# A change to a kernel

A Trainium2 kernel in raw Bass. Each change is traced through the code before it is run; then its result is given, and at the end why.

## The inputs

From the reference program:

~~~python
kernel_name = 'mk_early_fusion_embed_d4_tok_img768_r4_b00562'
~~~

The reference program's inputs, by name, type and shape:

~~~text
x: float32 [16, 3, 84, 84]
x_txt: int32 [16, 77]
L0_tok_conv_w: float32 [192, 3, 16, 16]
L0_tok_conv_b: float32 [192]
L0_tok_pos_table: float32 [1024, 192]
L0_txt_token_embeddings: float32 [50257, 192]
L0_attn_position_embeds: float32 [511, 192]
L0_attn_Wq: float32 [4, 48, 192]
L0_attn_Wk: float32 [4, 48, 192]
L0_attn_bk: float32 [768]
L0_attn_Wv: float32 [4, 48, 48]
L0_attn_bv: float32 [192]
L0_attn_r_kernel: float32 [192, 12, 64]
L0_attn_r_w_bias: float32 [12, 64]
L0_attn_r_r_bias: float32 [12, 64]
L0_attn_Wo: float32 [192, 192]
L0_attn_bo: float32 [192]
L0_attn_gamma: float32 [192]
L0_attn_beta: float32 [192]
L0_ffn_slots: float32 [64, 192]
L0_ffn_scale: float32 [64]
L0_ffn_fc1_weight: float32 [64, 192, 768]
L0_ffn_fc1_bias: float32 [64, 768]
L0_ffn_fc2_weight: float32 [64, 768, 192]
L0_ffn_fc2_bias: float32 [64, 192]
L0_ffn_norm_weight: float32 [192]
L1_attn_ln1_g: float32 [192]
L1_attn_ln1_b: float32 [192]
L1_attn_in_proj_w: float32 [192, 768]
L1_attn_conv_w: float32 [384, 4]
L1_attn_conv_b: float32 [384]
L1_attn_out_proj_w: float32 [384, 192]
L1_attn_ln2_g: float32 [192]
L1_attn_ln2_b: float32 [192]
L1_attn_qkv_w: float32 [192, 576]
L1_attn_qkv_b: float32 [576]
L1_attn_attn_proj_w: float32 [192, 192]
L1_attn_attn_proj_b: float32 [192]
L1_attn_ln3_g: float32 [192]
L1_attn_ln3_b: float32 [192]
L1_attn_ffn1_w: float32 [192, 768]
L1_attn_ffn1_b: float32 [768]
L1_attn_ffn2_w: float32 [768, 192]
L1_attn_ffn2_b: float32 [192]
L1_ffn_router_w: float32 [8, 192]
L1_ffn_w1: float32 [8, 512, 192]
L1_ffn_w2: float32 [8, 192, 512]
L2_attn_w_q: float32 [192, 768]
L2_attn_w_k: float32 [192, 768]
L2_attn_w_v: float32 [192, 768]
L2_attn_w_o: float32 [768, 192]
L2_attn_b_o: float32 [192]
L2_ffn_in_weight: float32 [768, 192]
L2_ffn_in_bias: float32 [768]
L2_ffn_out_weight: float32 [768, 192]
L3_attn_W_qkv: float32 [192, 576]
L3_attn_b_qkv: float32 [576]
L3_ffn_router_w: float32 [8, 192]
L3_ffn_w1: float32 [8, 192, 768]
L3_ffn_b1: float32 [8, 768]
L3_ffn_w2: float32 [8, 768, 192]
L3_ffn_b2: float32 [8, 192]
~~~

## The kernel

This version passes the check below. Parts that the changes do not touch are left out, as marked.

~~~python
from contextlib import ExitStack, contextmanager
import numpy as np
import concourse.bass as bass
from concourse import mybir
F32 = mybir.dt.float32
I32 = mybir.dt.int32
ACT = mybir.ActivationFunctionType
ALU = mybir.AluOpType
AX = mybir.AxisListType
NB = 16
T = 102
NPATCH = 25
D = 192
KD = 96
GB = 4
NG = NB // GB
TG = GB * T
HEADS = 12
HPU = 3
UPB = HEADS // HPU
TU = HPU * T
FF = 768
FT = FF // 128
NSLOT = 64
NE = 8
I1 = 512
INNER = 384
CT3 = INNER // 128
KCONV = 4
RING = 4
# ... lines 31 to 33 left out
EPS = 1e-5
# ... lines 35 to 37 left out
W1_LOADS = 6 + 8 + 8
W2_LOADS = 8 + 7
SBANKS, TBANKS, OBANKS, XBANKS, FBANKS = (0, 1), (2, 3), (4, 5), (6, 7), (2, 3, 6, 7)
class Count:
# ... lines 42 to 46 left out
        self.turns_of_banks = {}
    def now(self, name):
        n = self.total.get(name, 0) + self.turn.get(name, 0)
        per = self.per.get(name, 0)
        return n + self.i * per if self.i is not None and per else n
    def one(self, name, by=1):
        self.turn[name] = self.turn.get(name, 0) + by
        return by
    def take(self, name, by=1):
        self.one(name, by)
        return self.now(name)
    def bank(self, banks):
        n = self.turns_of_banks.get(banks, 0)
        self.turns_of_banks[banks] = n + 1
        return banks[n % len(banks)]
    def _settle(self, times):
        for name, n in self.turn.items():
            self.total[name] = self.total.get(name, 0) + n * times
        self.turn, self.per, self.turns_of_banks = {}, {}, {}
        self.i = None
    @contextmanager
    def loop(self, engine, times):
        self._settle(1)
        key = (self.who, self.loops)
        self.loops += 1
        self.per = dict(self.notes.get(key, {}))
        with engine.Fori(0, times) as i:
            self.i = i
            yield i
            self.notes[key] = dict(self.turn)
        self._settle(times)
def build(nc, t, out, scratch, flat, notes):
    ctx = ExitStack()
    with ctx:
        def sb(name, shape, dt=F32):
            return ctx.enter_context(nc.sbuf_tensor(name, shape, dt))
        sem = {}
# ... lines 84 to 86 left out
        H = sb("H", [T, NB, D])
        XN = sb("XN", [T, GB, D])
        X1 = sb("X1", [T, GB, D])
        XT = sb("XT", [KD, 2, TG])
# ... lines 91 to 97 left out
        HT = sb("HT", [128, FT, TG])
        W1 = [sb(f"W1_{r}", [KD, 2, FF]) for r in range(RING)]
        W2 = [sb(f"W2_{r}", [128, FT, D]) for r in range(RING)]
# ... lines 101 to 106 stand in the diff
        LG4, CW, DW = per_slot(PT[0]), per_slot(PB[1]), per_slot(PT[1])
# ... lines 108 to 124 left out
        LG = sb("LG", [T, NB, NE])
# ... lines 126 to 145 left out
        wq0, wk0, wv0 = a0(KD, 2, 384), a0(KD, 2, 384), a0(KD, 2, KD)
# ... lines 147 to 149 left out
        bv0, bo0, gamma0, beta0 = a0(T, D), a0(T, D), a0(T, D), a0(T, D)
        QR = a0(128, 6, TG)
        PR = a0(T, HEADS, NREL)
        POS = [a0(T, HEADS, T) for _ in range(2)]
# ... lines 154 to 159 left out
        fb1 = sb("fb1", [128, NSLOT, FT])
        fb2 = sb("fb2", [KD, 2, NSLOT])
        a1 = area()
        XALL = a1(KD, 2, NB * T)
        win1, wout1 = a1(KD, 2, 2 * INNER), a1(128, CT3, D)
        cw1, cb1 = a1(128, CT3, KCONV), a1(128, CT3)
        g1 = a1(KD, 3, 2)
        b1 = a1(KD, 3, 2)
        wqkv1, wqk1 = a1(KD, 2, 3 * D), a1(KD, 2, 2 * 384)
        bqk1, bv1 = a1(128, 6), a1(T, D)
        wp1, bp1 = a1(KD, 2, D), a1(T, D)
        wf1, bf1, wf2, bf2 = a1(KD, 2, FF), a1(128, FT), a1(128, FT, D), a1(T, D)
# ... lines 172 to 174 left out
        wq2, wk2, wv2 = a2(KD, 2, FF), a2(KD, 2, FF), a2(KD, 2, FF)
        wo2, bo2 = a2(128, 6, D), a2(T, D)
        wi2, bi2, wu2 = a2(KD, 2, FF), a2(128, FT), a2(128, FT, D)
        wqkv3, bqk3, bv3 = a2(KD, 2, 3 * D), a2(KD, 4), a2(T, D)
        decay = a2(T, T)
        rt3, bb1, bb2 = a2(KD, 2, NE), a2(128, NE, FT), a2(NE, D)
        psum = [ctx.enter_context(nc.psum_tensor(f"bank{k}", [128, 512], F32)) for k in range(8)]
# ... lines 182 to 185 left out
        signal("patches_loaded", "ids_loaded", "words_loaded", "w0_loaded", "w1_loaded", "w2_loaded",
               "slots_loaded",
               "constants_ready", "area_cleared", "w0_cleared", "padded",
# ... lines 189 to 195 stand in the diff
               "probs_in", "probs_ready",
# ... lines 197 to 214 left out
        def _(sp):
            at = Count("sp", notes)
            def load(dst, src, name):
                sp.dma_start(dst, src).then_inc(sem[name], at.one(name, 16))
# ... lines 219 to 237 left out
            for dst, name in ((SL, "slots"), (slS, "slot_scale"), (nw0, "norm_weight"), (fb1, "fc1_bias"),
                              (fb2, "fc2_bias"), (rt1, "router1")):
                load(dst if name == "slots" else dst[:], t[name], "slots_loaded")
# ... lines 241 to 252 stand in the diff
            with at.loop(sp, NG) as g:
                for bb in range(GB):
                    here = scratch[bass.ds(g * GB + bb, 1)].rearrange("o t n -> (o t) n")
                    sp.wait_ge(sem["pr_ready"], at.take("pr_ready"))
                    sp.dma_start(here, PR.rearrange("p h n -> p (h n)")
                                 ).then_inc(sem["pr_stored"], at.one("pr_stored", 16))
                    sp.wait_ge(sem["pr_stored"], at.now("pr_stored"))
                    if bb < 2:
                        sp.wait_ge(sem["pos_used"], at.now("pos_used"))
                    else:
                        sp.wait_ge(sem["pos_used"], at.take("pos_used"))
# ... lines 264 to 266 left out
# ... lines 267 to 277 stand in the diff
            with at.loop(sp, NG) as g:
                sp.wait_ge(sem["out_ready"], at.take("out_ready"))
                sp.dma_start(out[:, bass.ds(g * GB, GB), :], H[:, bass.ds(g * GB, GB), :]
                             ).then_inc(sem["out_stored"], at.one("out_stored", 16))
            sp.wait_ge(sem["out_stored"], 16 * NG)
        @block.gpsimd
        def _(pool):
            at = Count("pool", notes)
            def step(ins):
                ins.then_inc(sem["pool_step"], at.one("pool_step"))
                pool.wait_ge(sem["pool_step"], at.now("pool_step"))
# ... lines 289 to 308 left out
            def power(half, rows=T, width=GB):
                pool.wait_ge(sem["power_in"], at.take("power_in"))
# ... lines 311 to 373 stand in the diff
# ... lines 374 to 376 left out
            def step(ins):
                ins.then_inc(sem["vector_step"], at.one("vector_step"))
                dve.wait_ge(sem["vector_step"], at.now("vector_step"))
            def give(ins, name):
                ins.then_inc(sem[name], at.one(name))
            def full(k):
                dve.wait_ge(sem[f"bank_full{k}"], at.take(f"bank_full{k}"))
                return psum[k]
            def mark(name):
                n = at.bank(MARKS)
                give(dve.memset(marked[:, n:n + 1], 0.0), name)
            def free(ins, k):
                ins.then_inc(sem[f"bank_free{k}"], at.one(f"bank_free{k}"))
                dve.wait_ge(sem[f"bank_free{k}"], at.now(f"bank_free{k}"))
            def power(ins):
                give(ins, "power_in")
                dve.wait_ge(sem["power_out"], at.take("power_out"))
            def wide(ap, n):
                return ap.unsqueeze(2).to_broadcast([ap.shape[0], ap.shape[1], n])
            def layernorm(src, dst, eps=EPS, name=None):
                dve.sem_inc(sem["vector_passed"], 1)
                for bb in range(GB):
                    last = dve.bn_stats(ST[:, bb, :], src(bb))
                step(last)
                dve.sem_inc(sem["vector_passed"], 1)
                for bb in range(GB):
# ... lines 403 to 408 stand in the diff
                    give(last, name)
                    dve.wait_ge(sem[name], at.now(name))
                else:
# ... lines 412 to 417 stand in the diff
                k = at.bank(SBANKS)
                dve.wait_ge(sem["scores_ready"], at.take("scores_ready"))
# ... lines 420 to 422 left out
                if pos:
                    if unit == 0:
                        dve.wait_ge(sem[f"pos_loaded{bb % 2}"], at.take(f"pos_loaded{bb % 2}", 16))
                    ins = tt(p, scores, POS[bb % 2][:, HPU * unit:HPU * unit + HPU, :], ALU.add)
# ... lines 427 to 434 left out
                dve.wait_ge(sem["probs_in"], at.now("probs_in"))
# ... lines 436 to 442 left out
            def attention(dv, pos, finish):
                for s in range(STEPS):
                    if s < UNITS:
                        softmax_unit(s, pos)
                    if 0 <= s - 2 < UNITS:
                        norm_unit(s - 2, dv)
                    if last_of(s - 4) is not None:
                        bb = last_of(s - 4)
                        k = at.bank(OBANKS)
                        finish(bb, full(k)[0:T, 0:D], k)
# ... lines 453 to 466 left out
            def pairs(consume):
                for first in range(0, GB, 2):
                    k = at.bank(OBANKS)
                    o = full(k)
                    last = None
                    for bb in (first, first + 1):
                        last = consume(bb, o[0:T, (bb - first) * D:(bb - first + 1) * D])
                    free(last, k)
# ... lines 475 to 488 left out
            for first in range(0, NB, 2):
                k = at.bank(OBANKS)
                o = full(k)[0:NPATCH, 0:2 * D].rearrange("p (b d) -> p b d", b=2)
                for j in range(2):
# ... lines 493 to 511 stand in the diff
                dve.wait_ge(sem["yt_ready"], at.now("yt_ready"))
# ... lines 513 to 522 left out
                dve.wait_ge(sem["xn_ready"], at.now("xn_ready"))
# ... lines 524 to 534 left out
                give(dve.tensor_reduce(MX[:], LG4, AX.X, ALU.max), "slot_in")
                dve.wait_ge(sem["slot_in"], at.now("slot_in"))
                give(tt(CW, LG4, wide(MX[:], NSLOT), ALU.subtract), "probs_in")
                dve.wait_ge(sem["probs_in"], at.now("probs_in"))
                k = at.bank(SBANKS)
                dve.wait_ge(sem["scores_ready"], at.take("scores_ready"))
# ... lines 541 to 543 left out
                dve.wait_ge(sem["exp_ready"], at.take("exp_ready"))
# ... lines 545 to 547 left out
                dve.wait_ge(sem["exp_ready"], at.take("exp_ready"))
# ... lines 549 to 580 stand in the diff
                    y = HT[:, c, :].rearrange("p (b t) -> p b t", b=GB)
                    step(ts(y, src, cw1[:, c, 3:4], cb1[:, c:c + 1], ALU.mult, ALU.add))
                    for lag in (1, 2):
                        step(stt(y[:, :, lag:], src[:, :, :T - lag], cw1[:, c, 3 - lag:4 - lag],
                                 y[:, :, lag:], ALU.mult, ALU.add))
# ... lines 586 to 610 stand in the diff
                dve.wait_ge(sem["exp_ready"], at.take("exp_ready"))
# ... lines 612 to 630 left out
            def experts():
                for e in range(NE):
                    with at.loop(dve, NG) as g:
                        for bb0 in range(0, GB, 2):
                            k = at.bank(OBANKS)
                            o = full(k)
                            for j in range(2):
                                w = E1[1][:, bass.ds(g * GB + bb0 + j, 1), e]
                                hh = h_of(g)(bb0 + j)
# ... lines 640 to 646 stand in the diff
            k = at.bank(OBANKS)
# ... lines 648 to 654 left out
# ... lines 655 to 673 stand in the diff
# ... lines 674 to 677 left out
                k = at.bank(SBANKS)
# ... lines 679 to 686 stand in the diff
            mark("router_ready")
# ... lines 688 to 695 left out
        def _(act):
            at = Count("act", notes)
            activation = act.activation
            def give(ins, name):
                ins.then_inc(sem[name], at.one(name))
            def full(k):
                act.wait_ge(sem[f"bank_full{k}"], at.take(f"bank_full{k}"))
                return psum[k]
            def free(ins, k):
                give(ins, f"bank_free{k}")
            def mark(name):
                n = at.bank(MARKS)
                give(activation(amarked[:, n:n + 1], ident[0:1, 0:1], ACT.Copy), name)
# ... lines 709 to 723 left out
                act.wait_ge(sem["probs_in"], at.take("probs_in"))
# ... lines 725 to 773 left out
            with at.loop(act, NG) as g:
# ... lines 775 to 785 left out
                activation(YT[:, 0, :, bass.ds(g * GB, GB)], src[:, 0], ACT.Copy)
# ... lines 787 to 795 stand in the diff
                free(activation(Y2[b % 2], full(k)[0:NSLOT, 0:D], ACT.Copy), k)
            act.wait_ge(sem["w1_loaded"], 16 * W1_LOADS)
            act.wait_ge(sem["padded"], 1)
            with at.loop(act, NG) as g:
                turned(XT, g1[:, 0, :], b1[:, 0, :])
                for c in range(CT3):
                    k = at.bank(TBANKS)
# ... lines 803 to 814 stand in the diff
                with at.loop(act, NG) as g:
                    turned(XT)
                    mark("xt_ready")
# ... lines 818 to 822 left out
            act.wait_ge(sem["w2_loaded"], 16 * W2_LOADS)
            with at.loop(act, NG) as g:
# ... lines 825 to 829 left out
                attention(64, 0.125)
# ... lines 831 to 836 stand in the diff
                    free(activation((QT, KT)[dst // 2][0:KD, dst % 2, :], full(k)[0:KD, 0:TG], ACT.Identity,
                                    bias=bqk3[:, dst:dst + 1]), k)
# ... lines 839 to 848 left out
        def _(pe):
            at = Count("pe", notes)
            def claim(banks):
                k = at.bank(banks)
                pe.wait_ge(sem[f"bank_free{k}"], at.now(f"bank_full{k}") + 1)
                return k, psum[k]
            def filled(ins, k):
                ins.then_inc(sem[f"bank_full{k}"], at.one(f"bank_full{k}"))
                return k, at.now(f"bank_full{k}")
            def moved(*fillings):
                for k, n in fillings:
                    pe.wait_ge(sem[f"bank_free{k}"], n + 1)
# ... lines 861 to 867 stand in the diff
                    k, p = claim(XBANKS)
# ... lines 869 to 873 left out
# ... lines 874 to 879 stand in the diff
                return [(x[:, part, cols(bb)], w[:, part, n0:n1]) for part in range(w.shape[1])]
            def pairs(pieces):
                out = []
                for first in range(0, GB, 2):
                    k, p = claim(OBANKS)
                    for bb in (first, first + 1):
                        last = product(p[0:T, (bb - first) * D:(bb - first + 1) * D], pieces(bb))
                    out.append(filled(last, k))
                return out
# ... lines 889 to 918 left out
                        last.then_inc(sem["scores_ready"], at.one("scores_ready"))
                    if 0 <= s - 1 < UNITS:
                        pe.wait_ge(sem["probs_ready"], at.take("probs_ready"))
# ... lines 922 to 954 left out
            pe.wait_ge(sem["xn_ready"], at.take("xn_ready"))
            k, p = claim(XBANKS)
            for part in range(2):
# ... lines 958 to 963 stand in the diff
# ... lines 964 to 970 left out
            for p6 in range(6):
                k, p = claim(TBANKS)
                r_moved.append(filled(product(p[:, 0:NREL], [(rker[:, part, p6 * 128:(p6 + 1) * 128],
                                                              posT[:, part, :]) for part in range(2)]), k))
# ... lines 975 to 987 stand in the diff
                    for bb in (first, first + 1):
                        for part in range(2):
# ... lines 990 to 996 stand in the diff
# ... lines 997 to 1004 left out
            with at.loop(pe, NG) as g:
# ... lines 1006 to 1010 left out
                pe.wait_ge(sem["slot_in"], at.take("slot_in"))
# ... lines 1012 to 1016 left out
                last.then_inc(sem["scores_ready"], at.one("scores_ready"))
                pe.wait_ge(sem["slot_in"], at.take("slot_in"))
# ... lines 1019 to 1023 left out
                pe.wait_ge(sem["slot_in"], at.take("slot_in"))
# ... lines 1025 to 1034 left out
                                         start=True, stop=True)
# ... lines 1036 to 1069 stand in the diff
                if s < NB:
# ... lines 1071 to 1085 left out
            pe.wait_ge(sem["w1_loaded"], 16 * W1_LOADS)
            pe.wait_ge(sem["padded"], 1)
            with at.loop(pe, NG) as g:
                xt()
                for c in range(CT3):
                    k, p = claim(SBANKS)
                    filled(product(p[:, 0:TG], two(win1, c * 128, (c + 1) * 128)), k)
                    k, p = claim(TBANKS)
# ... lines 1094 to 1099 stand in the diff
                    k, p = claim(XBANKS)
                    qk.append(filled(product(p[:, 0:TG], two(wqk1, dst * 128, (dst + 1) * 128)), k))
# ... lines 1102 to 1107 stand in the diff
                with at.loop(pe, NG) as g:
                    xt()
                    k, p = claim(OBANKS)
                    for bb in range(GB):
                        last = product(p[0:T, bb * NE:(bb + 1) * NE], token_rows(XT, bb, w, 0, NE))
                    filled(last, k)
                    at.take("xt_copied")
                pe.wait_ge(sem["xt_copied"], at.now("xt_copied"))
            def experts(tiles):
                for e in range(NE):
                    r = e % RING
                    pe.wait_ge(sem[f"w1_loaded{r}"], at.take(f"w1_loaded{r}", 16))
                    pe.wait_ge(sem[f"w2_loaded{r}"], at.take(f"w2_loaded{r}", 16))
# ... lines 1121 to 1123 left out
            pe.wait_ge(sem["router_ready"], at.take("router_ready"))
# ... lines 1125 to 1128 left out
            pe.wait_ge(sem["w2_loaded"], 16 * W2_LOADS)
            with at.loop(pe, NG) as g:
                xt()
                qk = []
# ... lines 1133 to 1142 left out
                attention(64, 2, 64, wo2)
# ... lines 1144 to 1149 stand in the diff
                    k, p = claim(XBANKS)
# ... lines 1151 to 1174 left out
def laid_out(i):
# ... lines 1176 to 1187 left out
    qkv_b = a["L1_attn_qkv_b"]
# ... lines 1189 to 1194 stand in the diff
        "pos_rows": a["L0_tok_pos_table"][pos_ids], "conv_b": rows(a["L0_tok_conv_b"], NPATCH),
# ... lines 1196 to 1202 left out
        "slots": a["L0_ffn_slots"], "slot_scale": a["L0_ffn_scale"][:, None],
# ... lines 1204 to 1210 stand in the diff
        "conv1_b": per128(a["L1_attn_conv_b"]),
# ... lines 1212 to 1214 left out
# ... lines 1215 to 1227 stand in the diff
def program(nc, shapes, notes):
# ... lines 1229 to 1246 left out
~~~

## The check

Each version is built for the chip and then run in the instruction-level simulator with its race detector on. The run must end, and the outputs must be finite and agree with the reference within bounds. A version can fail by a data race, a semaphore race, a deadlock, NaN or inf, wrong values, a read of memory that it has not written, or a refusal by the build. The simulator fills memory that was never written with NaN and refuses most reads of bytes that still belong to an earlier tile.

## Change 1, to the kernel above

~~~diff
--- before.py
+++ after.py
@@ -101,6 +101,7 @@
         SLOTS = sb("SLOTS", [128, 2 * 2 * NSLOT * NB + NB * T])
         YT = SLOTS[0:KD, 0:2048].rearrange("p (k s b) -> p k s b", k=2, s=NSLOT)
         Y2T = SLOTS[0:KD, 2048:4096].rearrange("p (k s b) -> p k s b", k=2, s=NSLOT)
+        XA = SLOTS[0:T, 0:NB * D].rearrange("p (b d) -> p b d", b=NB)
         CT = SLOTS[0:NSLOT, 4096:4096 + NB * T].rearrange("p (b t) -> p b t", b=NB)
         per_slot = lambda buf: buf[:].rearrange("p h t -> p (h t)")[:, 0:GB * NSLOT].rearrange(
             "p (b s) -> p b s", b=GB)
@@ -189,7 +190,7 @@
                "vector_step", "pool_step",
                "vector_passed", "tensor_passed",
                "power_in", "power_out",
-               "xn_ready",
+               "xn_ready", "xn_taken",
                "xt_ready",
                "xt_copied",
                "scores_ready",
@@ -241,12 +242,11 @@
             def fill(r, w1, w2, rounds=1):
                 sp.wait_ge(sem[f"w1_used{r}"], at.now(f"w1_used{r}"))
                 at.one(f"w1_used{r}", rounds)
-                sp.dma_start(W1[r][:, :, 0:w1.shape[1]], w1.rearrange("(k p) f -> p k f", p=KD)
+                sp.dma_start(W1[r][:, :, 0:w1.shape[2]], w1
                              ).then_inc(sem[f"w1_loaded{r}"], 16)
                 sp.wait_ge(sem[f"w2_used{r}"], at.now(f"w2_used{r}"))
                 at.one(f"w2_used{r}")
-                k2 = w2.shape[0] // 128
-                sp.dma_start(W2[r][:, 0:k2, :], w2.rearrange("(k p) o -> p k o", p=128)
+                sp.dma_start(W2[r][:, 0:w2.shape[1], :], w2
                              ).then_inc(sem[f"w2_loaded{r}"], 16)
             for r in range(RING):
                 fill(r, t["fc1"][r], t["fc2"][r])
@@ -267,11 +267,29 @@
                     sp.dma_start(POS[bb % 2], shifted).then_inc(sem[f"pos_loaded{bb % 2}"], 16)
                 for _ in range(2):
                     at.one("pos_used")
+            def load_area(pieces, name):
+                for dst, src, p in pieces:
+                    load(dst, t[src].rearrange("(k p) n -> p k n", p=p) if p else t[src], name)
+            sp.wait_ge(sem["attn0_done"], 1)
+            sp.wait_ge(sem["area_cleared"], 1)
+            load_area(((win1, "in_proj", KD), (wout1, "out_proj", 128), (wqkv1, "qkv1", KD), (wp1, "proj1", KD),
+                       (wf1, "ffn1", KD), (wf2, "ffn2", 128), (cw1, "conv1_w", 0), (cb1, "conv1_b", 0),
+                       (g1, "ln_g", 0), (b1, "ln_b", 0), (bv1, "v1_b", 0), (bp1, "proj1_b", 0),
+                       (bf1, "ffn1_b", 0), (bf2, "ffn2_b", 0)), "w1_loaded")
+            for q in range(2):
+                for u in range(UPB):
+                    load(bqk1[32 * u:32 * u + 16, 3 * q:3 * q + 3], t["qk1_b"][q, u], "w1_loaded")
             with at.loop(sp, NSLOT // RING - 1) as j:
                 for r in range(RING):
                     s = bass.ds(j * RING + RING + r, 1)
-                    fill(r, t["fc1"][s].rearrange("o i f -> (o i) f"), t["fc2"][s].rearrange("o i f -> (o i) f"))
+                    fill(r, t["fc1"][s].rearrange("o p k f -> (o p) k f"), t["fc2"][s].rearrange("o p k f -> (o p) k f"))
             for e in range(NE):
+                if e == RING:
+                    sp.wait_ge(sem["attn1_done"], 1)
+                    load_area(((wq2, "q2", KD), (wk2, "k2", KD), (wv2, "v2", KD), (wo2, "o2", 128),
+                               (wi2, "in2", KD), (wu2, "up2", 128), (wqkv3, "qkv3", KD), (rt3, "router3", KD),
+                               (bo2, "o2_b", 0), (bi2, "in2_b", 0), (bqk3, "qk3_b", 0), (bv3, "v3_b", 0),
+                               (decay, "decay", 0), (bb1, "m3b1", 0), (bb2, "m3b2", 0)), "w2_loaded")
                 fill(e % RING, t["m1w1"][e], t["m1w2"][e], NG)
             for e in range(NE):
                 fill(e % RING, t["m3w1"][e], t["m3w2"][e], NG)
@@ -311,63 +329,53 @@
                 pool.tensor_tensor(RS[0:rows, 0:width], VE[0:rows, 0:width], expo[0:rows, half, 0:width],
                                    ALU.pow).then_inc(sem["power_out"], at.one("power_out"))
             power(1, NSLOT, 1)
+            def powers(n):
+                for _ in range(n):
+                    power(0)
+            powers(1)
+            with at.loop(pool, NG - 1):
+                powers(2)
+            powers(1)
+            pool.wait_ge(sem["attn0_done"], 1)
+            pool.memset(bqk1, 0.0).then_inc(sem["area_cleared"], 1)
             with at.loop(pool, NG):
-                power(0)
-                power(0)
-            pool.wait_ge(sem["attn0_done"], 1)
+                powers(2)
+                power(1)
             step(pool.memset(wqk1, 0.0))
-            step(pool.memset(bqk1, 0.0))
-            def load(dst, src, name):
-                pool.dma_start(dst, src).then_inc(sem[name], at.one(name, 16))
-            for dst, name, p in ((win1, "in_proj", KD), (wout1, "out_proj", 128), (wqkv1, "qkv1", KD),
-                                 (wp1, "proj1", KD), (wf1, "ffn1", KD), (wf2, "ffn2", 128)):
-                load(dst, t[name].rearrange("(k p) n -> p k n", p=p), "w1_loaded")
-            for dst, name in ((cw1, "conv1_w"), (cb1, "conv1_b"), (g1, "ln_g"), (b1, "ln_b"), (bv1, "v1_b"),
-                              (bp1, "proj1_b"), (bf1, "ffn1_b"), (bf2, "ffn2_b")):
-                load(dst, t[name], "w1_loaded")
-            for q in range(2):
-                for u in range(UPB):
-                    load(bqk1[32 * u:32 * u + 16, 3 * q:3 * q + 3], t["qk1_b"][q, u], "w1_loaded")
-            pool.wait_ge(sem["w1_loaded"], at.now("w1_loaded"))
+            pool.wait_ge(sem["w1_loaded"], 16 * W1_LOADS)
             for k in range(2):
                 for q in range(2):
                     dst = wqk1[:, k, q * 384:(q + 1) * 384].rearrange("p (j u d) -> p u j d", j=HPU, d=32)
                     src = wqkv1[:, k, q * D:(q + 1) * D].rearrange("p (u j d) -> p u j d", j=HPU, d=16)
                     last = pool.tensor_copy(dst[:, :, :, 0:16], src)
             last.then_inc(sem["padded"], 1)
-            with at.loop(pool, NG):
-                power(0)
-                power(0)
-                power(1)
-            with at.loop(pool, NG):
-                power(0)
-                power(0)
+            def gate():
                 for c in range(CT3):
                     pool.wait_ge(sem["gate_ready"], at.take("gate_ready"))
                     pool.tensor_tensor(QT[:, c, :], HT[:, c, :], HT[:, 3 + c, :], ALU.mult
                                        ).then_inc(sem["gated"], at.one("gated"))
-                power(0)
-                power(0)
+            powers(2)
+            with at.loop(pool, NG - 1):
+                powers(2)
+                gate()
+            powers(1)
+            gate()
+            with at.loop(pool, 2 * NG - 1):
+                powers(1)
             def router_copies():
-                with at.loop(pool, NG) as g:
-                    power(0)
+                def copy(g):
                     pool.wait_ge(sem["xt_ready"], at.take("xt_ready"))
                     pool.tensor_copy(XALL[:, :, bass.ds(g * TG, TG)], XT[:]
                                      ).then_inc(sem["xt_copied"], at.one("xt_copied"))
-            pool.wait_ge(sem["attn1_done"], 1)
-            for dst, name, p in ((wq2, "q2", KD), (wk2, "k2", KD), (wv2, "v2", KD), (wo2, "o2", 128),
-                                 (wi2, "in2", KD), (wu2, "up2", 128), (wqkv3, "qkv3", KD), (rt3, "router3", KD)):
-                load(dst, t[name].rearrange("(k p) n -> p k n", p=p), "w2_loaded")
-            for dst, name in ((bo2, "o2_b"), (bi2, "in2_b"), (bqk3, "qk3_b"), (bv3, "v3_b"), (decay, "decay"),
-                              (bb1, "m3b1"), (bb2, "m3b2")):
-                load(dst, t[name], "w2_loaded")
+                powers(1)
+                with at.loop(pool, NG - 1) as g:
+                    powers(1)
+                    copy(g)
+                copy(NG - 1)
+            router_copies()
             pool.memset(V[:], 1.0).then_inc(sem["constants_ready"], 1)
-            router_copies()
-            with at.loop(pool, NG):
-                power(0)
-            with at.loop(pool, NG):
-                power(0)
-                power(0)
+            with at.loop(pool, 3 * NG):
+                powers(1)
             router_copies()
         @block.vector
         def _(dve):
@@ -403,6 +411,8 @@
                     last = dve.bn_aggr(MV[:, bb, :], ST[:, bb, :])
                 step(last)
                 power(ts(VE[:], MV[:, :, 1], eps, None, ALU.add))
+                if name:
+                    dve.wait_ge(sem["xn_taken"], at.now(name))
                 for bb in range(GB):
                     last = ts(dst(bb), src(bb), MV[:, bb, 0:1], RS[:, bb:bb + 1], ALU.subtract, ALU.mult)
                 if name:
@@ -412,6 +422,18 @@
                     step(last)
             xn = lambda bb: XN[:, bb, :]
             x1 = lambda bb: X1[:, bb, :]
+            def group(buf, g):
+                return buf[:, bass.ds(g * GB, GB), :]
+            def spread(v):
+                return v.unsqueeze(1).to_broadcast([T, GB, D])
+            def in_turns(prepare, consume, then):
+                with at.loop(dve, NG - 1) as g:
+                    prepare(g + 1)
+                    consume(g)
+                then()
+                consume(NG - 1)
+            def a_of(g):
+                return lambda bb: XA[:, bass.ds(g * GB + bb, 1), :].rearrange("p o d -> p (o d)")
             def h_of(g):
                 return lambda bb: H[:, bass.ds(g * GB + bb, 1), :].rearrange("p o d -> p (o d)")
             def softmax_unit(n, pos):
@@ -493,19 +515,18 @@
                     last = tt(H[0:NPATCH, first + j, :], o[:, j, :], posE[:, 0, :], ALU.add)
                 free(last, k)
             dve.wait_ge(sem["w0_loaded"], W0_LOADS)
-            with at.loop(dve, NG) as g:
-                h = h_of(g)
-                layernorm(h, xn, name="xn_ready")
+            def prepare_a0(g):
+                layernorm(h_of(g), xn, name="xn_ready")
+                step(tt(group(XA, g), XN[:], spread(bo0), ALU.add))
+            def attend_0(g):
                 values(V, 16, bv0)
-                def finish(bb, o, k):
-                    free(tt(X1[:, bb, :], o, XN[:, bb, :], ALU.add), k)
-                    step(tt(X1[:, bb, :], X1[:, bb, :], bo0, ALU.add))
-                attention(16, True, finish)
-                layernorm(x1, x1, eps=1e-9)
-                for bb in range(GB):
-                    step(tt(X1[:, bb, :], X1[:, bb, :], gamma0, ALU.mult))
-                    step(tt(X1[:, bb, :], X1[:, bb, :], beta0, ALU.add))
-                    step(tt(h(bb), h(bb), x1(bb), ALU.add))
+                attention(16, True, lambda bb, o, k: free(tt(a_of(g)(bb), o, a_of(g)(bb), ALU.add), k))
+                layernorm(a_of(g), a_of(g), eps=1e-9)
+                step(tt(group(XA, g), group(XA, g), spread(gamma0), ALU.mult))
+                step(tt(group(XA, g), group(XA, g), spread(beta0), ALU.add))
+                step(tt(group(H, g), group(H, g), group(XA, g), ALU.add))
+            prepare_a0(0)
+            in_turns(prepare_a0, attend_0, lambda: None)
             mark("attn0_done")
             with at.loop(dve, NG) as g:
                 layernorm(h_of(g), x1)
@@ -549,32 +570,37 @@
                 step(dve.tensor_reduce(SM[0:NSLOT, :], DP, AX.X, ALU.add))
                 step(dve.reciprocal(RC[0:NSLOT, :], SM[0:NSLOT, :]))
                 give(tt(DP, DP, wide(RC[0:NSLOT, :], T), ALU.mult), "slot_in")
-            with at.loop(dve, NSLOT // RING) as j:
-                for half in range(2):
-                    k = at.bank(SBANKS)
-                    dve.wait_ge(sem["scores_ready"], at.take("scores_ready"))
-                    o = psum[k][:, 0:2 * FT * NB].rearrange("p (a b) -> p a b", b=NB)
-                    bias = fb1[:, bass.ds(j * RING + 2 * half, 2), :].rearrange("p s k -> p (s k)")
-                    dst = HT[:, half, 0:2 * FT * NB].rearrange("p (a b) -> p a b", b=NB)
-                    give(tt(dst, o, wide(bias, NB), ALU.add), "probs_in")
-                for half in range(2):
-                    k = at.bank(OBANKS)
-                    o = full(k)[0:KD, 0:4 * NB].rearrange("p (s m b) -> p s m b", s=2, m=2)
-                    for m in range(2):
-                        where = bass.ds(j * RING + 2 * half, 2)
-                        last = tt(Y2T[:, m, where, :], o[:, :, m, :], wide(fb2[:, m, where], NB), ALU.add)
-                    free(last, k)
-                    mark(f"w2_used{2 * half}")
-                    mark(f"w2_used{2 * half + 1}")
+            def slot_hidden(r):
+                dve.wait_ge(sem["scores_ready"], at.take("scores_ready"))
+                o = psum[SBANKS[r % 2]][:, 0:FT * NB].rearrange("p (a b) -> p a b", b=NB)
+                return o, HT[:, r % 2, 0:FT * NB].rearrange("p (a b) -> p a b", b=NB)
+            def slot_bias(s, r):
+                o, dst = slot_hidden(r)
+                give(tt(dst, o, wide(fb1[:, s, :].rearrange("p o k -> p (o k)"), NB), ALU.add), "probs_in")
+            def slot_output(s, r):
+                k = OBANKS[r % 2]
+                o = full(k)[0:KD, 0:2 * NB].rearrange("p (m b) -> p m b", m=2)
+                bias = wide(fb2[:, :, s].rearrange("p m o -> p (m o)"), NB)
+                free(tt(Y2T[:, :, s, :].rearrange("p m o b -> p (m o) b"), o, bias, ALU.add), k)
+                mark(f"w2_used{r}")
+            slot_bias(bass.ds(0, 1), 0)
+            with at.loop(dve, NSLOT // RING - 1) as j:
+                for r in range(RING):
+                    slot_bias(bass.ds(j * RING + r + 1, 1), (r + 1) % RING)
+                    slot_output(bass.ds(j * RING + r, 1), r)
+            for r in range(RING):
+                if r < RING - 1:
+                    slot_bias(bass.ds(NSLOT - RING + r + 1, 1), r + 1)
+                slot_output(bass.ds(NSLOT - RING + r, 1), r)
             for first in range(0, NB, 2):
                 k = at.bank(OBANKS)
                 o = full(k)[0:T, 0:2 * D].rearrange("p (b d) -> p b d", b=2)
                 free(tt(H[:, first:first + 2, :], H[:, first:first + 2, :], o, ALU.add), k)
             dve.wait_ge(sem["padded"], 1)
-            with at.loop(dve, NG) as g:
-                h = h_of(g)
-                layernorm(h, x1)
-                layernorm(x1, xn, name="xn_ready")
+            def prepare_c1(g):
+                layernorm(h_of(g), a_of(g))
+                layernorm(a_of(g), xn, name="xn_ready")
+            def convolve(g):
                 for c in range(CT3):
                     k = at.bank(SBANKS)
                     src = full(k)[:, 0:TG].rearrange("p (b t) -> p b t", b=GB)
@@ -586,25 +612,30 @@
                     give(stt(y[:, :, 3:], src[:, :, :T - 3], cw1[:, c, 0:1], y[:, :, 3:],
                              ALU.mult, ALU.add), "conv_ready")
                     mark(f"bank_free{k}")
-                pairs(lambda bb, o: tt(X1[:, bb, :], X1[:, bb, :], o, ALU.add))
-                layernorm(x1, xn, name="xn_ready")
+                pairs(lambda bb, o: tt(a_of(g)(bb), a_of(g)(bb), o, ALU.add))
+            def prepare_a1(g):
+                layernorm(a_of(g), xn, name="xn_ready")
+                step(tt(group(XA, g), group(XA, g), spread(bp1), ALU.add))
+            def attend_1(g):
                 values(V, 16, bv1)
-                def finish(bb, o, k):
-                    free(tt(X1[:, bb, :], X1[:, bb, :], o, ALU.add), k)
-                    step(tt(X1[:, bb, :], X1[:, bb, :], bp1, ALU.add))
-                attention(16, False, finish)
-                layernorm(x1, xn, name="xn_ready")
-                pairs(lambda bb, o: tt(X1[:, bb, :], X1[:, bb, :], o, ALU.add))
-                for bb in range(GB):
-                    step(tt(X1[:, bb, :], X1[:, bb, :], bf2, ALU.add))
-                    step(tt(h(bb), h(bb), x1(bb), ALU.add))
+                attention(16, False, lambda bb, o, k: free(tt(a_of(g)(bb), a_of(g)(bb), o, ALU.add), k))
+            def prepare_f1(g):
+                layernorm(a_of(g), xn, name="xn_ready")
+                step(tt(group(XA, g), group(XA, g), spread(bf2), ALU.add))
+            def mlp_1(g):
+                pairs(lambda bb, o: tt(a_of(g)(bb), a_of(g)(bb), o, ALU.add))
+                step(tt(group(H, g), group(H, g), group(XA, g), ALU.add))
+            def prepare_h(g):
+                layernorm(h_of(g), xn, name="xn_ready")
+            prepare_c1(0)
+            in_turns(prepare_c1, convolve, lambda: prepare_a1(0))
+            in_turns(prepare_a1, attend_1, lambda: prepare_f1(0))
+            in_turns(prepare_f1, mlp_1, lambda: prepare_h(0))
             mark("attn1_done")
-            def router_inputs():
-                with at.loop(dve, NG) as g:
-                    layernorm(h_of(g), xn, name="xn_ready")
-                    k = at.bank(OBANKS)
-                    o = full(k)[0:T, 0:GB * NE].rearrange("p (b e) -> p b e", b=GB)
-                    free(dve.tensor_copy(LG[:, bass.ds(g * GB, GB), :], o), k)
+            def logits(g):
+                k = at.bank(OBANKS)
+                o = full(k)[0:T, 0:GB * NE].rearrange("p (b e) -> p b e", b=GB)
+                free(dve.tensor_copy(LG[:, bass.ds(g * GB, GB), :], o), k)
             def probabilities():
                 step(dve.tensor_reduce(E2[0][:], LG[:], AX.X, ALU.max))
                 give(tt(E1[0], LG[:], wide(E2[0][:], NE), ALU.subtract), "probs_in")
@@ -640,7 +671,7 @@
                                 last = stt(hh, o[0:T, j * D:(j + 1) * D], w, hh, ALU.mult, ALU.add)
                             free(last, k)
                     mark(f"w2_used{e % RING}")
-            router_inputs()
+            in_turns(prepare_h, logits, lambda: None)
             probabilities()
             mark("router_ready")
             best_two()
@@ -655,19 +686,15 @@
             experts()
             dve.wait_ge(sem["w2_loaded"], 16 * W2_LOADS)
             dve.wait_ge(sem["constants_ready"], 2)
-            with at.loop(dve, NG) as g:
-                h = h_of(g)
-                layernorm(h, xn, name="xn_ready")
+            def prepare_a2(g):
+                layernorm(h_of(g), xn, name="xn_ready")
+                step(tt(group(H, g), group(H, g), spread(bo2), ALU.add))
+            def attend_2(g):
                 values(V, 64, None)
-                def finish(bb, o, k):
-                    free(tt(h(bb), h(bb), o, ALU.add), k)
-                    step(tt(h(bb), h(bb), bo2, ALU.add))
-                attention(64, False, finish)
-            with at.loop(dve, NG) as g:
-                h = h_of(g)
-                layernorm(h, xn, name="xn_ready")
-                pairs(lambda bb, o: tt(h(bb), h(bb), o, ALU.add))
-                layernorm(h, xn, name="xn_ready")
+                attention(64, False, lambda bb, o, k: free(tt(h_of(g)(bb), h_of(g)(bb), o, ALU.add), k))
+            def mlp_2(g):
+                pairs(lambda bb, o: tt(h_of(g)(bb), h_of(g)(bb), o, ALU.add))
+            def attend_3(g):
                 for first in range(0, GB, 2):
                     k = at.bank(OBANKS)
                     o = full(k)
@@ -679,8 +706,12 @@
                 o = full(k)[0:T, 0:TG].rearrange("p (b t) -> p b t", b=GB)
                 free(stt(PT[0][:], o, float(np.float32(1) / np.sqrt(np.float32(D))),
                          decay.unsqueeze(1).to_broadcast([T, GB, T]), ALU.mult, ALU.mult), k)
-                pairs(lambda bb, o: tt(h(bb), h(bb), o, ALU.add))
-            router_inputs()
+                mlp_2(g)
+            prepare_a2(0)
+            in_turns(prepare_a2, attend_2, lambda: prepare_h(0))
+            in_turns(prepare_h, mlp_2, lambda: prepare_h(0))
+            in_turns(prepare_h, attend_3, lambda: prepare_h(0))
+            in_turns(prepare_h, logits, lambda: None)
             probabilities()
             best_two()
             share()
@@ -787,9 +818,9 @@
                 free(activation(YT[:, 1, :, bass.ds(g * GB, GB)], src[:, 1], ACT.Copy), k)
                 mark("yt_ready")
             with at.loop(act, NSLOT // RING) as j:
-                for half in range(2):
+                for r in range(RING):
                     act.wait_ge(sem["probs_in"], at.take("probs_in"))
-                    h = HT[:, half, 0:2 * FT * NB]
+                    h = HT[:, r % 2, 0:FT * NB]
                     give(activation(h, h, ACT.Gelu), "probs_ready")
             for b in range(NB):
                 k = at.bank(XBANKS)
@@ -803,12 +834,14 @@
                     free(activation(HT[:, 3 + c, :], full(k)[:, 0:TG], ACT.Silu), k)
                     act.wait_ge(sem["conv_ready"], at.take("conv_ready"))
                     give(activation(HT[:, c, :], HT[:, c, :], ACT.Silu), "gate_ready")
+            with at.loop(act, NG) as g:
                 turned(XT, g1[:, 1, :], b1[:, 1, :])
                 for dst in range(6):
                     k = at.bank(XBANKS)
                     free(activation((QT, KT)[dst // 3][:, dst % 3, :], full(k)[:, 0:TG], ACT.Identity,
                                     bias=bqk1[:, dst:dst + 1]), k)
                 attention(16, 0.25)
+            with at.loop(act, NG) as g:
                 turned(XT, g1[:, 2, :], b1[:, 2, :])
                 hidden(FT, ACT.Gelu, lambda m: bf1[:, m:m + 1])
             def router_inputs():
@@ -831,6 +864,7 @@
             with at.loop(act, NG) as g:
                 turned(XT)
                 hidden(FT, ACT.Gelu, lambda m: bi2[:, m:m + 1])
+            with at.loop(act, NG) as g:
                 turned(XT)
                 for dst in range(4):
                     k = at.bank(XBANKS)
@@ -861,7 +895,14 @@
             def product(dst, pieces):
                 for n, (lhsT, rhs) in enumerate(pieces):
                     last = pe.matmul(dst, lhsT, rhs, start=n == 0, stop=n == len(pieces) - 1)
+                    if n == 0 and len(pieces) > 1:
+                        say_taken(last)
                 return last
+            fresh = []
+            def say_taken(ins):
+                if fresh:
+                    fresh.clear()
+                    ins.then_inc(sem["xn_taken"], 1)
             def turn_group(src):
                 out = []
                 for part in range(2):
@@ -874,6 +915,7 @@
             def xt():
                 pe.wait_ge(sem["xn_ready"], at.take("xn_ready"))
                 moved(*turn_group(XN))
+                fresh.append(True)
             def two(w, n0, n1, x=XT):
                 return [(w[:, part, n0:n1], x[:, part, :]) for part in range(2)]
             def token_rows(x, bb, w, n0=0, n1=D):
@@ -958,6 +1000,7 @@
                 last = pe.transpose(p[0:KD, part * NSLOT:(part + 1) * NSLOT], SL2[:, part * KD:(part + 1) * KD],
                                     ident[0:NSLOT, 0:NSLOT])
             filled(last, k)
+            fresh.append(True)
             pe.wait_ge(sem["patches_loaded"], 64)
             for first in range(0, NB, 2):
                 k, p = claim(OBANKS)
@@ -975,13 +1018,6 @@
             moved(*r_moved[-2:])
             with at.loop(pe, NG) as g:
                 xt()
-                qk = []
-                for w in (wq0, wk0):
-                    for p6 in range(6):
-                        k, p = claim(XBANKS)
-                        part, c = p6 // 3, (p6 % 3) * 128
-                        qk.append(filled(pe.matmul(p[:, 0:TG], w[:, part, c:c + 128], XT[:, part, :],
-                                                   start=True, stop=True), k))
                 v_moved = []
                 for first in range(0, GB, 2):
                     k, p = claim(OBANKS)
@@ -990,7 +1026,15 @@
                             c = (bb - first) * D + part * KD
                             last = pe.matmul(p[0:T, c:c + KD], XT[:, part, cols(bb)], wv0[:, part, :],
                                              start=True, stop=True)
+                            say_taken(last)
                     v_moved.append(filled(last, k))
+                qk = []
+                for w in (wq0, wk0):
+                    for p6 in range(6):
+                        k, p = claim(XBANKS)
+                        part, c = p6 // 3, (p6 % 3) * 128
+                        qk.append(filled(pe.matmul(p[:, 0:TG], w[:, part, c:c + 128], XT[:, part, :],
+                                                   start=True, stop=True), k))
                 moved(*qk[-2:], *v_moved)
                 def pos(bb):
                     for pair in POS_PAIRS:
@@ -1036,34 +1080,37 @@
                 y_moved = filled(last, k)
             last_bank = y_moved[0]
             pe.wait_ge(sem[f"bank_free{last_bank}"], at.now(f"bank_full{last_bank}") + 1)
-            with at.loop(pe, NSLOT // RING) as j:
-                for half in range(2):
-                    k = at.bank(SBANKS)
-                    for n in range(2):
-                        r = 2 * half + n
-                        pe.wait_ge(sem[f"w1_loaded{r}"], at.take(f"w1_loaded{r}", 16))
-                        for m in range(FT):
-                            c = (n * FT + m) * NB
-                            last = product(psum[k][:, c:c + NB],
-                                           [(W1[r][:, part, m * 128:(m + 1) * 128],
-                                             YT[:, part, bass.ds(j * RING + r, 1), :].rearrange("p o b -> p (o b)"))
-                                            for part in range(2)])
-                    last.then_inc(sem["scores_ready"], at.one("scores_ready"))
-                for half in range(2):
-                    k, p = claim(OBANKS)
-                    pe.wait_ge(sem["probs_ready"], at.take("probs_ready"))
-                    for n in range(2):
-                        r = 2 * half + n
-                        pe.wait_ge(sem[f"w2_loaded{r}"], at.take(f"w2_loaded{r}", 16))
-                        for m in range(2):
-                            for f in range(FT):
-                                c = (n * FT + f) * NB
-                                last = pe.matmul(p[0:KD, (n * 2 + m) * NB:(n * 2 + m + 1) * NB],
-                                                 W2[r][:, f, m * KD:(m + 1) * KD], HT[:, half, c:c + NB],
-                                                 start=f == 0, stop=f == FT - 1)
-                                if m == 0 and f == 0:
-                                    last.then_inc(sem[f"w1_used{r}"], at.one(f"w1_used{r}"))
-                    o_moved = filled(last, k)
+            def slot_in(s, r):
+                k = SBANKS[r % 2]
+                pe.wait_ge(sem[f"w1_loaded{r}"], at.take(f"w1_loaded{r}", 16))
+                for m in range(FT):
+                    last = product(psum[k][:, m * NB:(m + 1) * NB],
+                                   [(W1[r][:, part, m * 128:(m + 1) * 128],
+                                     YT[:, part, s, :].rearrange("p o b -> p (o b)")) for part in range(2)])
+                last.then_inc(sem["scores_ready"], at.one("scores_ready"))
+            def slot_out(r, done_with=None):
+                k = OBANKS[r % 2]
+                pe.wait_ge(sem[f"bank_free{k}"], at.now(f"bank_full{k}") + 1)
+                pe.wait_ge(sem["probs_ready"], at.take("probs_ready"))
+                pe.wait_ge(sem[f"w2_loaded{r}"], at.take(f"w2_loaded{r}", 16))
+                for m in range(2):
+                    for f in range(FT):
+                        last = pe.matmul(psum[k][0:KD, m * NB:(m + 1) * NB], W2[r][:, f, m * KD:(m + 1) * KD],
+                                         HT[:, r % 2, f * NB:(f + 1) * NB], start=f == 0, stop=f == FT - 1)
+                        if m == 0 and f == 0 and done_with is not None:
+                            last.then_inc(sem[f"w1_used{done_with}"], at.one(f"w1_used{done_with}"))
+                return filled(last, k)
+            slot_in(bass.ds(0, 1), 0)
+            pe.wait_ge(sem["scores_ready"], at.now("scores_ready"))
+            pe.sem_inc(sem["w1_used0"], at.one("w1_used0"))
+            with at.loop(pe, NSLOT // RING - 1) as j:
+                for r in range(RING):
+                    slot_in(bass.ds(j * RING + r + 1, 1), (r + 1) % RING)
+                    slot_out(r, (r + 1) % RING)
+            for r in range(RING):
+                if r < RING - 1:
+                    slot_in(bass.ds(NSLOT - RING + r + 1, 1), r + 1)
+                o_moved = slot_out(r, r + 1 if r < RING - 1 else None)
             pe.wait_ge(sem[f"bank_free{o_moved[0]}"], at.now(f"bank_full{o_moved[0]}") + 1)
             y2 = {}
             for s in range(NB + 1):
@@ -1094,6 +1141,7 @@
                     filled(product(p[:, 0:TG], two(win1, INNER + c * 128, INNER + (c + 1) * 128)), k)
                 pe.wait_ge(sem["gated"], at.take("gated", CT3))
                 pairs(lambda bb: token_rows(QT[:, 0:CT3, :], bb, wout1))
+            with at.loop(pe, NG) as g:
                 xt()
                 qk = []
                 for dst in range(6):
@@ -1102,6 +1150,7 @@
                 v_moved = pairs(lambda bb: token_rows(XT, bb, wqkv1, 2 * D, 3 * D))
                 moved(*qk[-2:], *v_moved)
                 attention(16, 4, 16, wp1)
+            with at.loop(pe, NG) as g:
                 xt()
                 mlp(FT, wf1, lambda part: XT[:, part, :], wf2)
             def router_inputs(w):
@@ -1144,6 +1193,7 @@
             with at.loop(pe, NG) as g:
                 xt()
                 mlp(FT, wi2, lambda part: XT[:, part, :], wu2)
+            with at.loop(pe, NG) as g:
                 xt()
                 qk = []
                 for dst in range(4):
@@ -1189,6 +1239,7 @@
     far = np.arange(T)[None, :] - np.arange(T)[:, None]
     decay = np.where(far >= 0, np.float32(0.99) ** far.astype(np.float32), np.float32(0)).astype(np.float32)
     tiled = lambda v: v.reshape(-1, 2, 2, HPU, 64).transpose(0, 1, 3, 2, 4).reshape(v.shape)
+    in_rows = lambda v, p: v.reshape(v.shape[0], -1, p, v.shape[2]).transpose(0, 2, 1, 3)
     t = {
         "patchT": patches,
         "convT": a["L0_tok_conv_w"].reshape(D, KP).T.reshape(KP // 128, 128, D).transpose(1, 0, 2),
@@ -1204,7 +1255,7 @@
         "norm_weight": rows(a["L0_ffn_norm_weight"]),
         "fc1_bias": a["L0_ffn_fc1_bias"].reshape(NSLOT, FT, 128).transpose(2, 0, 1),
         "fc2_bias": a["L0_ffn_fc2_bias"].reshape(NSLOT, 2, KD).transpose(2, 1, 0),
-        "fc1": a["L0_ffn_fc1_weight"], "fc2": a["L0_ffn_fc2_weight"],
+        "fc1": in_rows(a["L0_ffn_fc1_weight"], KD), "fc2": in_rows(a["L0_ffn_fc2_weight"], 128),
         "in_proj": a["L1_attn_in_proj_w"], "out_proj": a["L1_attn_out_proj_w"], "qkv1": a["L1_attn_qkv_w"],
         "proj1": a["L1_attn_attn_proj_w"], "ffn1": a["L1_attn_ffn1_w"], "ffn2": a["L1_attn_ffn2_w"],
         "conv1_w": a["L1_attn_conv_w"].reshape(CT3, 128, KCONV).transpose(1, 0, 2),
@@ -1215,13 +1266,13 @@
         "v1_b": rows(qkv_b[2 * D:]), "proj1_b": rows(a["L1_attn_attn_proj_b"]),
         "ffn1_b": per128(a["L1_attn_ffn1_b"]), "ffn2_b": rows(a["L1_attn_ffn2_b"]),
         "router1": a["L1_ffn_router_w"].T.reshape(2, KD, NE).transpose(1, 0, 2),
-        "m1w1": a["L1_ffn_w1"].transpose(0, 2, 1), "m1w2": a["L1_ffn_w2"].transpose(0, 2, 1),
+        "m1w1": in_rows(a["L1_ffn_w1"].transpose(0, 2, 1), KD), "m1w2": in_rows(a["L1_ffn_w2"].transpose(0, 2, 1), 128),
         "q2": tiled(a["L2_attn_w_q"]), "k2": tiled(a["L2_attn_w_k"]), "v2": a["L2_attn_w_v"], "o2": a["L2_attn_w_o"],
         "o2_b": rows(a["L2_attn_b_o"]), "in2": a["L2_ffn_in_weight"].T, "in2_b": per128(a["L2_ffn_in_bias"]),
         "up2": a["L2_ffn_out_weight"],
         "qkv3": a["L3_attn_W_qkv"], "qk3_b": a["L3_attn_b_qkv"][:2 * D].reshape(4, KD).T,
         "v3_b": rows(a["L3_attn_b_qkv"][2 * D:]), "decay": decay,
-        "router3": a["L3_ffn_router_w"].T, "m3w1": a["L3_ffn_w1"], "m3w2": a["L3_ffn_w2"],
+        "router3": a["L3_ffn_router_w"].T, "m3w1": in_rows(a["L3_ffn_w1"], KD), "m3w2": in_rows(a["L3_ffn_w2"], 128),
         "m3b1": a["L3_ffn_b1"].reshape(NE, FT, 128).transpose(2, 0, 1), "m3b2": a["L3_ffn_b2"],
     }
     return {k: np.ascontiguousarray(v) for k, v in t.items()}
~~~

### Trace

1. The hunks in order.
   - `XA`: a view of `SLOTS` columns 0..3071 on T partitions, over `YT` and half of `Y2T`.
   - New semaphore `xn_taken`.
   - `fill` takes weights already in row layout; `in_rows` on the host makes them.
   - SP takes over the area loads from Pool.
   - Pool: `powers`, `gate`, peeled loops, `router_copies` rewritten.
   - DVE `layernorm` waits on `xn_taken`; `in_turns` runs NG-1 trips in a loop, then one consume outside it.
   - DVE phases 0, 1, 2, 3 and the router go through `in_turns`. The slot MLP handles one slot at a time with explicit banks.
   - ACT: one slot at a time, and loops split.
   - PE: `say_taken`, values before q/k, `slot_in`/`slot_out`, loops split.

2. Weight layout. `in_rows(fc1, 96)` gives [64, 96, 2, 768], so `t["fc1"][r]` is [96, 2, 768] and `w1.shape[2]` is 768. `fc2` is [64, 128, 6, 192] with `w2.shape[1]` = 6. `"o p k f -> (o p) k f"` keeps the partitions in dim 0. These shapes agree.

3. Are Pool's powers as many as DVE's layernorms?
   - Phase 0: DVE does 1 + 3·2 + 1 = 8. Pool does 1 + 3·2 + 1 = 8.
   - Convolution: DVE does 2, then 3·2, then 1 (`prepare_a1(0)`) before the last `convolve`. Pool has `powers(2)`, three of `powers(2); gate()`, `powers(1)`, `gate()`. Same order.
   - Attention 1 and MLP 1: DVE does 3 + 1 + 3 + 1 = 8. Pool does 2·4-1 = 7, plus the leading `powers(1)` of `router_copies`. Then 3 on each side.
   - Later: DVE does 1+3+1+3+1+3+1+3 = 16. Pool does 12 + 4 = 16.
   
   The counts match.

4. Can `xn_taken` stall or admit an early write? `prepare_a0(1)` waits for `at.now("xn_ready")`, which counts every earlier XN publication. PE appends to `fresh` in `xt()` and at the slot turn, and the next multi-piece product, or the value matmul, raises it once. Each raise after an `xt()` follows `moved(*turn_group(XN))`, so the transposes have read XN and ACT has evacuated them. Besides `xn_ready`, PE needs from DVE only free O banks to reach the first value matmul of group g, and DVE freed those before preparing g+1. Moving values ahead of q/k keeps that true. The publication in the layer-0 slot loop is read by PE in lines left out (1006 to 1010), so that count cannot be confirmed. In the printed phases it closes.

5. Does `XA` collide with `YT` or `Y2T`? Phase 0 uses `XA` until `attn0_done`. ACT writes `YT` only after later DVE results. `prepare_c1(0)` writes `XA` after DVE has drained the final `OBANKS` products, which depend on the last use of `Y2T`. `CT` starts at 4096, beyond 3072. No overlap in time.

6. Slot MLP by hand.
   - PE: `slot_in(0)`, then trip j=0, r=0: `slot_in(1, r=1)` on bank 1, `slot_out(0)` on bank 4. At r=3, `slot_in(4, r=0)` on bank 0, `slot_out` on bank 5.
   - DVE: `slot_bias(0)`, then `slot_bias(1)`, `slot_output(0)`. Same order.
   - Overwriting S bank 0 for slot 2 comes after PE's `probs_ready` wait for slot 0, hence after DVE read the bank. HT half 0 is rewritten at slot 2 only after `slot_output(0)`, which waits for the bank filled by the matmuls reading it.
   - `w1_used0` first comes from `pe.sem_inc` after PE waits on `scores_ready`; later raises ride on matmuls behind the last read. The last trip peels slots 60..63: `slot_in` for 61, 62, 63, and `slot_out` four times. 64 slots on each engine, and 16·4 on ACT.

7. SP's area loads. They wait for `attn0_done`, and for `area_cleared` for the `bqk1` memset. The second set waits for `attn1_done` before expert 4's fill. The first four fills need only slot-phase `w*_used`, so `attn1_done` does not depend on the waiting loads. `wqk1` is cleared by Pool before its copies, and no load targets it. This closes.

8. Do the bank rotations still agree? `bank()` picks `banks[n % len(banks)]` from `turns_of_banks`, and only `_settle`, called at a loop's entry and exit, clears it. In the old code every loop ended in `_settle`, so each engine left a phase at index 0. `in_turns` now ends with `consume(NG - 1)` outside any loop. Between two `in_turns` calls the next `at.loop` entry clears the leftover. For phases 0 to 1, and inside phases 2 and 3, that holds: the peeled body starts at 0 after the loop exit and is followed by another loop.

9. What follows `in_turns(prepare_h, logits, lambda: None)` at the first router? Its peeled `logits(3)` executes `k = at.bank(OBANKS)`: index 0, bank 4, and the count becomes 1. Then come `probabilities()`, `mark("router_ready")`, `best_two()`, and the unchanged main-level line `k = at.bank(OBANKS)` (old line 647). `mark` turns only MARKS. Unless a helper's unseen part holds a loop, n is 1 and k is bank 5. Before the change the router loop had settled and k was 4.

10. What does PE do there? Its `router_inputs(w)` is still `with at.loop(pe, NG)`, with one `claim(OBANKS)` per trip (bank 4), then a settle. After `router_ready` its next O claim has index 0, bank 4. The claim itself is in lines left out (1125 to 1128), but those lines are unchanged and matched DVE's bank 4 before.

11. Follow the values. PE fills bank 4 and raises `bank_full4`. DVE, at the consumer of k, waits for `bank_full5` at one above its total; the router trips used only bank 4, so nothing has raised it. PE goes on to the experts, whose first O claim is bank 4 again and waits `bank_free4` ≥ count + 1. That free should have come from DVE, which now waits on bank 5. Bank 5's first fill in the experts lies behind that claim. PE waits for DVE and DVE waits for PE. ACT, Pool and SP then stop behind them.

12. The final router has the same leftover, but nothing is printed after it that claims an O bank before the output except the body of `experts`; the run would not get there.

13. Weighing: powers, slot pipeline, `XA` and loads close on printed lines. The certain-looking fault is the rotation left at 1 by the peeled `logits`, against PE's settled 0. It is independent of timing, and no race comes before it in the traced phases. The forecast is a stall just after the first router, with DVE waiting on `bank_full5`. The remaining doubt is the hidden helper bodies and PE lines 1125 to 1128.

Verdict before the run: it deadlocks (chance of passing: 9 in 100).

### Result

The version failed with a data race.

~~~text
RaceCondition: Single-core race (core 0)
WRITE(XT) without proper synchronization with prior op READ(XT) which is Pool instruction #98, but this WRITE is only synchronized with Pool instructions through #97.
Prior Instruction I-552 :  PL TensorCopy out=[dt.float32@AREA_set:R[Pool_tmp_557][[13620, 96], [1632, 2], [1, 408]]] in=[dt.float32@XT_set:[[816, 96], [1, 816]]]  update:S[xt_copied]++1
Current Instruction I-6331 : ACT Activation wait:S[bank_full6]>=R[Activation_tmp_6328] out=[dt.float32@XT_set:[[816, 96], [1, 408]]] in=[dt.float32@bank6_set:[[512, 96], [1, 408]], 0, 1, 0] func=ActivationFunctionType.Copy  update:S[bank_free6]++1
~~~

## Trying a fix

The message names ACT's copy from `bank6` into `XT` against Pool TensorCopy #98, which reads `XT` and raises `xt_copied`; ACT is ordered only behind Pool #97. Those are `turned(XT)` and `copy(g)` in `router_copies`. Formerly Pool copied group g before the power for g+1, so the next `xn_ready` implied the copy. The added `powers(1)` before `copy(g)` and `prepare(g + 1)` before `consume(g)` remove that order. PE can transpose g+1 and fill bank 6 while Pool still reads. PE only counts `xt_copied` inside its loop and waits after it. A wait there orders both `XT` parts and serves both routers, keeping the early power. Steps 9 to 11 also name a leftover O-bank turn, a likely later stall; settling after the peeled consume restores the old state.

~~~diff
--- before.py
+++ after.py
@@ -433,4 +433,5 @@
                 then()
                 consume(NG - 1)
+                at._settle(1)
             def a_of(g):
                 return lambda bb: XA[:, bass.ds(g * GB + bb, 1), :].rearrange("p o d -> p (o d)")
@@ -1161,5 +1162,5 @@
                         last = product(p[0:T, bb * NE:(bb + 1) * NE], token_rows(XT, bb, w, 0, NE))
                     filled(last, k)
-                    at.take("xt_copied")
+                    pe.wait_ge(sem["xt_copied"], at.take("xt_copied"))
                 pe.wait_ge(sem["xt_copied"], at.now("xt_copied"))
             def experts(tiles):
~~~

PE's next transposes now follow the Pool copy, and `bank_full6` carries that order to ACT. Pool's copy needs the power request for g+1, which DVE issues before it consumes group g, so the wait closes no cycle. `_settle(1)` preserves semaphore totals and only restarts the bank turns, as the old loop exit did. Left-out helpers and the later phases, not yet shown clean by the run, are the main doubt. Chance of passing: 77 in 100.

The patched version passed the check.

The run confirms that the patched order passes the whole check; it was not run on a chip. The wait cures the race and keeps the power taken ahead. It gives up PE's transposes of the next group during Pool's copy, and makes the wait kept after PE's loop redundant. `at._settle(1)` was not tested alone: DVE's leftover turn shows on printed lines, but the stall rests on left-out ones, so it is not proven.

## Why change 1 failed

The deciding rule is that a write to a buffer needs an order behind every earlier read of it. Before the change, Pool's own program order gave it: the power for the next group stood behind the copy.

A chip could be harmed too: the Trainium skill's architecture page says that engines run in parallel and synchronize only through semaphores, so ACT could overwrite columns that Pool is still copying into `XALL`.

The trace in hindsight. Step 3 stopped short. It took Pool's "leading `powers(1)` of `router_copies`" as a number to balance and ended with "The counts match". They do, but it did not ask what the moved power had been ordering. The removed lines put `power(0)` before the copy in every trip, and the new ones spend one power earlier still. Beside PE's bare `at.take("xt_copied")`, that showed that nothing held group 1's `XT` write behind copy 0. Step 4 asked this question for XN alone; `xn_taken` says nothing about Pool's read of `XT`. Step 13's "no race comes before it" did not hold, and the run ended in a race, not in the deadlock of the verdict.

The bank fault of steps 9 to 11 is a separate matter. The peeled `logits` leaves DVE's OBANKS turn at 1 before the next `k = at.bank(OBANKS)`. A stall there is likely, but no run shows it: the failing version met the race first, and the patched version restarts the turns with `at._settle(1)`.

To carry over. When a software pipeline moves a helper's step for group g+1 ahead of its read of group g, check which buffer reuse the old order protected, and find what now orders the next write behind that read. Where the two are on different engines, that order must run through semaphore waits, directly or by way of other engines.
